# A change to a kernel

A Trainium2 kernel in raw Bass. Each change is traced through the code before it is run; then its result is given, and at the end why.

## The inputs

From the reference program:

~~~python
kernel_name = 'mk_hybrid_d1_jaxref_r8_df8f7e'
~~~

The reference program's inputs, by name, type and shape:

~~~text
L0_attn_a_hidden_state: float32 [4, 512, 128]
L0_attn_a_Wq: float32 [128, 32]
L0_attn_a_bq: float32 [32]
L0_attn_a_Wk: float32 [128, 32]
L0_attn_a_bk: float32 [32]
L0_attn_a_Wv: float32 [128, 32]
L0_attn_a_bv: float32 [32]
L0_attn_a_Wg: float32 [128, 32]
L0_attn_a_bg: float32 [32]
L0_attn_a_Wo: float32 [32, 128]
L0_attn_a_bo: float32 [128]
L0_attn_b_in_proj_w: float32 [128, 512]
L0_attn_b_conv_w: float32 [256, 4]
L0_attn_b_conv_b: float32 [256]
L0_attn_b_x_proj_w: float32 [256, 40]
L0_attn_b_dt_proj_w: float32 [8, 256]
L0_attn_b_dt_proj_b: float32 [256]
L0_attn_b_A_log: float32 [256, 16]
L0_attn_b_D_skip: float32 [256]
L0_attn_b_out_proj_w: float32 [256, 128]
L0_ffn_Wqkv: float32 [6, 128, 3072]
L0_ffn_q_scale: float32 [6, 64]
L0_ffn_k_scale: float32 [6, 64]
L0_ffn_Wo: float32 [6, 1024, 128]
L0_ffn_ln_g: float32 [6, 128]
L0_ffn_ln_b: float32 [6, 128]
L0_ffn_W1: float32 [6, 128, 682]
L0_ffn_b1: float32 [6, 682]
L0_ffn_W2: float32 [6, 341, 128]
L0_ffn_b2: float32 [6, 128]
~~~

## The kernel

This version passes the check below. Parts that the changes do not touch are left out, as marked.

~~~python
import numpy as np
import concourse.bass as bass
from concourse import mybir
from contextlib import ExitStack
F32 = mybir.dt.float32
F32R = mybir.dt.float32r
BF16 = mybir.dt.bfloat16
I32 = mybir.dt.int32
ALU = mybir.AluOpType
ACT = mybir.ActivationFunctionType
AX = mybir.AxisListType
P = 128
B, T, D = 4, 512, 128
EPS = 1e-5
DEPTH, HEADS, DH, WIN = 6, 16, 64, 32
INNER = HEADS * DH
HP = HEADS // 2
QK_SCALE = 8.0
DI = int(D * 4 * 2 / 3)
DT_TILES = [(0, 128), (128, 128), (256, DI - 256)]
TILES = T // P
WPT = P // WIN
CH = 512
NCH = 3 * INNER // CH
HC = CH // DH
QKC = 2 * INNER // CH
WQ = 3 * INNER // 4
PHASE = DEPTH * B
RSQ_K = 8.0 / 3.0
RSQ_C = (2.0 * RSQ_K ** 3) ** 2
MAGIC = 0x5F3759DF
MASKED = -1e30
NVEC = 9
GK = 32
RING = 4
NST, DIN, RANK, CONV = 16, 256, 8, 4
XPW = RANK + 2 * NST
SHIFT = 2 * (CONV - 1)
LOG1P = [float(c) for c in np.polynomial.chebyshev.Chebyshev.interpolate(
    lambda e: np.log1p(e) / e, 9, domain=[0, 1]).convert(kind=np.polynomial.Polynomial).coef]
def cnt(it, per_unit, j, k=0):
    return it * (TILES * per_unit) + (per_unit * j + k)
def wait(eng, sem, value):
    if isinstance(value, int) and value <= 0:
        return
    eng.wait_ge(sem, value)
def build(nc, a):
    ctx = ExitStack()
    with ctx:
        def sb(name, shape, dt=F32):
            return ctx.enter_context(nc.sbuf_tensor(name, shape, dt))
        def sem(name):
            return ctx.enter_context(nc.semaphore(name))
        xm = sb("x_main", [P, B, T])
        xf = sb("x_ffn", [P, B, T + 1])
# ... lines 56 to 62 left out
        CONSTS = ((ident, "ident"), (center, "center"), (mean, "mean"), (onehot, "onehot"), (maskrow, "maskrow"))
# ... lines 64 to 69 left out
        psum = ctx.enter_context(nc.psum_tensor("psum", [P, 8, CH], F32))
# ... lines 71 to 80 left out
        lnc_mm, lnx_ev, lnv_mm, lnstd_done, ln_rs, ln_diag_done, ln_spread = (
            sem(n) for n in ("lnc_mm", "lnx_ev", "lnv_mm", "lnstd_done", "ln_rs", "ln_diag_done", "ln_spread"))
# ... lines 83 to 88 left out
        def fsb(name, shape, dt=F32):
            return fctx.enter_context(nc.sbuf_tensor(name, shape, dt))
# ... lines 91 to 100 left out
            m["xh"] = fsb("xs_hi", [P, 2, P], F32R)
            m["xl"] = fsb("xs_lo", [P, 2, P], F32R)
# ... lines 103 to 191 left out
        S = {n: sem(n) for n in (
# ... lines 193 to 198 left out
        ln_done = [sem("ln0_done"), S["stream"], sem("ln2_done"), sem("ln3_done")]
# ... lines 200 to 203 left out
                nc.tensor.wait_ge(S["xs_lo"], cnt(it, 1, u, 1))
                nc.tensor.wait_ge(S["wconv"], layer * B + B)
# ... lines 206 to 215 left out
            nc.tensor.matmul(proj_ps[c % 2], xl, wh, start=False, stop=True).then_inc(S["qkv_mm"], 1)
        def pe_qk_t(it, u, after, groups):
            for g in groups:
                nc.tensor.wait_ge(S["rot_done"], cnt(it, QKC, u, g + 1))
                if g >= 2:
                    nc.tensor.wait_ge(S["qkT_ev"], cnt(it, 4, u, g - 1))
                elif after:
                    nc.tensor.wait_ge(S["pT_ev"], cnt(it, 2, u - 2, g + 1))
                for i in range(4):
                    last = nc.tensor.transpose(tr_ps[g % 2][:, i * P:(i + 1) * P],
                                               m["qk"][:, u % 2, (4 * g + i) * P:(4 * g + i + 1) * P],
                                               ident[:, :])
                last.then_inc(S["qkT_mm"], 1)
# ... lines 229 to 241 left out
        def pe_scores(it, u, half):
            t = u % TILES
            if half == 0:
                nc.tensor.wait_ge(S["qkT_ev"], cnt(it, 4, u, 4))
                for g in range(2):
                    wait(nc.tensor, S["exp1_done" if g else "sub_done"], cnt(it, 1, u))
                    nc.tensor.matmul(s_ps[g], onehot[64 * g:64 * g + 64, 1 if t == 0 else 0, :],
                                     maskrow[64 * g:64 * g + 64, :], start=True, stop=False,
# ... lines 250 to 261 left out
        def pe_pv(it, u, half):
            for hp in range(4 * half, 4 * half + 4, 2):
                for w in range(WPT):
                    for j in range(2):
                        for par in range(2):
# ... lines 267 to 272 left out
                            if half == 1 and hp == 6 and w == WPT - 1 and j == 1:
                                last.then_inc(S["o_mm"], 1)
        def pe_pv_ready(it, u, mlp):
            nc.tensor.wait_ge(vp_sem[u % 2], it * 512 + 256 * (u // 2 + 1))
            nc.tensor.wait_ge(S["pT_ev"], cnt(it, 2, u, 2))
            wait(nc.tensor, S["d1_ev"], cnt(it, 1, u))
            if mlp:
                pe_pv_banks(it - 1, u)
        def pe_pv_banks(e, u):
            if u == 0:
                nc.tensor.wait_ge(S["xc_ev"], 2 * (e + 1))
                nc.tensor.wait_ge(S["logv_done"], e + 1)
            elif u == 1:
                nc.tensor.wait_ge(S["h_done"], 2 * e + 1)
            elif u == 2:
                nc.tensor.wait_ge(S["hidden_done"], e + 1)
            else:
                nc.tensor.wait_ge(S["stream"], B + e + 1)
        def pe_wo(it, u):
            t = u % TILES
            if t == 0:
                nc.tensor.wait_ge(S["wo_in"], ((it + u // TILES) // B + 1) * 16)
            nc.tensor.wait_ge(S["oT_ev"], cnt(it, 2, u, 2))
            for hp in range(HP):
                last = nc.tensor.matmul(o_ps[0][:, 0:P], m["wo"][:, hp, :], m["ot"][:, hp, :],
                                        start=(hp == 0), stop=(hp == HP - 1))
            last.then_inc(S["d1_mm"], 1)
        def pe_center(e):
            nc.tensor.wait_ge(S["d1_ev"], cnt(e, 1, TILES))
            nc.tensor.matmul(o_ps[0], center[:, :], xf[:, e % B, 0:T], start=True, stop=True).then_inc(S["d2_mm"], 1)
        def pe_var(e):
            nc.tensor.wait_ge(S["xc_ev"], 2 * (e + 1))
            nc.tensor.matmul(o_ps[1], mean[:, :], ln_sq[:, :], start=True, stop=True).then_inc(S["d3_mm"], 1)
# ... lines 306 to 318 left out
        def pe_down(e, added_):
            nc.tensor.wait_ge(S["d1_ev"], added_)
            nc.tensor.wait_ge(S["w2_in"], (e // B + 1) * 32)
            nc.tensor.wait_ge(S["hidden_done"], e + 1)
            for j, (_, n) in enumerate(DT_TILES):
                last = nc.tensor.matmul(o_ps[0], m["w2"][:n, j, :], m["h"][:n, j, :], start=(j == 0), stop=(j == 2))
            last.then_inc(S["d5_mm"], 1)
        def pe_body(it, mlp, ahead):
            for u in range(TILES):
                added_ = cnt(it, 1, u)
# ... lines 329 to 388 left out
        def act_square(it, u, c):
            nc.scalar.wait_ge(S["qkv_mm"], cnt(it, NCH, u, c + 1))
            wait(nc.scalar, S["red_done"], cnt(it, QKC, u, c - 1))
            nc.scalar.activation(m["sq"][:, c % 2, :], proj_ps[c % 2], ACT.Square).then_inc(S["sq_done"], 1)
        def act_v(it, u, c):
            nc.scalar.wait_ge(S["qkv_mm"], cnt(it, NCH, u, QKC + c + 1))
            if c == 0:
                wait(nc.scalar, vp_sem[u % 2], it * 512 + 256 * (u // 2))
                wait(nc.scalar, vp_sem[(u + 1) % 2], it * 512 + 256 * ((u - 1) // 2 + 1))
            nc.scalar.activation(
                m["v"][:, u % 2, :, 256 * c:256 * c + 256].rearrange("p a (i e) -> p i a e", e=DH),
                proj_ps[c % 2].rearrange("p (i a e) -> p i a e", a=2, e=DH), ACT.Copy).then_inc(S["v_ev"], 1)
        def act_out_t(it, u):
            nc.scalar.wait_ge(S["o_mm"], cnt(it, 2, u, 2))
            wait(nc.scalar, S["d1_mm"], cnt(it, 1, u))
            for g in range(2):
                nc.scalar.activation(m["ot"][:, 4 * g:4 * g + 4, :], o_ps[g].rearrange("p (i q) -> p i q", i=4), ACT.Copy)\
                    .then_inc(S["oT_ev"], 1)
        def act_qk_t(it, u, groups):
            t = u % TILES
            wait(nc.scalar, S["s_mm"], cnt(it, 2, u))
            for g in groups:
                nc.scalar.wait_ge(S["qkT_mm"], cnt(it, 4, u, g + 1))
                hp = 4 * (g % 2)
                out = (m["qt"][:, hp:hp + 4, :] if g < 2
                       else m["kt"][:, hp:hp + 4, WIN + t * P:WIN + (t + 1) * P])
                nc.scalar.activation(out, tr_ps[g % 2].rearrange("p (i q) -> p i q", i=4), ACT.Copy)\
                    .then_inc(S["qkT_ev"], 1)
        def act_probs_t(it, u):
            for g in range(2):
                nc.scalar.wait_ge(S["pT_mm"], cnt(it, 2, u, g + 1))
                wait(nc.scalar, S["o_mm"], cnt(it, 2, u - 1, 2))
                nc.scalar.activation(m["pt"][:, 4 * g:4 * g + 4, :], tr_ps[g].rearrange("p (i q) -> p i q", i=4),
                                     ACT.Copy).then_inc(S["pT_ev"], 1)
        def act_exp_odd(it, u):
            nc.scalar.wait_ge(S["max_done"], cnt(it, 1, u, 1))
            wait(nc.scalar, S["pT_mm"], cnt(it, 2, u))
            wait(nc.scalar, S["den_done"], cnt(it, 1, u))
            for hp in range(HP):
                last = nc.scalar.activation(m["p"][:, hp, 1, :], s_ps[1][:, 2 * WIN * hp:2 * WIN * (hp + 1)], ACT.Exp,
                                            bias=m["mx"][:, 1, hp:hp + 1],
                                            accum_out=m["den"][:, 1, hp:hp + 1])
            last.then_inc(S["exp1_done"], 1)
        def act_exp_even(it, u):
            nc.scalar.wait_ge(S["sub_done"], cnt(it, 1, u, 1))
            nc.scalar.activation(m["p"][:, :, 0, :], m["p"][:, :, 0, :], ACT.Exp)\
                .then_inc(S["exp0_done"], 1)
        def act_center(e):
            nc.scalar.wait_ge(S["d2_mm"], e + 1)
            wait(nc.scalar, S["xn1"], e)
            nc.scalar.activation(ln_xc[:, :], o_ps[0], ACT.Copy).then_inc(S["xc_ev"], 1)
            wait(nc.scalar, S["d5_mm"], e)
            nc.scalar.activation(ln_sq[:, :], o_ps[0], ACT.Square).then_inc(S["xc_ev"], 1)
        def act_rstd(e):
            nc.scalar.wait_ge(S["d3_mm"], e + 1)
            wait(nc.scalar, S["hidden_done"], e)
            nc.scalar.activation(ln_rstd[:, :], o_ps[1], ACT.Ln, bias=eps_t[:, :]).then_inc(S["logv_done"], 1)
            nc.scalar.wait_ge(S["logv_done"], e + 1)
            nc.scalar.activation(ln_rstd[:, :], ln_rstd[:, :], ACT.Exp, scale=-0.5).then_inc(S["rstd_done"], 1)
        def act_gelu(e, j):
            n = DT_TILES[j][1]
            nc.scalar.wait_ge(S["d4_mm"], 3 * e + j + 1)
            if j == 0:
                nc.scalar.wait_ge(S["vec_in"], (e // B + 1) * 16)
            if j == 0:
                wait(nc.scalar, S["hidden_done"], e)
            if j == 2:
                nc.scalar.wait_ge(S["h_done"], 2 * e + 1)
            nc.scalar.activation(m["gl"][:n, j % 2, :], o_ps[1][:n, :], ACT.Gelu,
                                 bias=m["vec"][:n, 5 + j:6 + j]).then_inc(S["gelu_done"], 1)
        def act_body(it, mlp, ahead):
            for u in range(TILES):
                proj, nxt = ahead or u + 2 < TILES, ahead or u + 1 < TILES
                if nxt:
                    act_qk_t(it, u + 1, (0, 1))
                if proj:
                    act_square(it, u + 2, 2)
                if nxt:
                    act_qk_t(it, u + 1, (2, 3))
                if proj:
                    act_square(it, u + 2, 3)
                if mlp and u == 0:
                    act_center(it - 1)
                if mlp and u in (1, 2):
                    act_gelu(it - 1, u - 1)
                act_probs_t(it, u)
                if proj:
                    act_v(it, u + 2, 0)
                if mlp and u == 0:
                    act_rstd(it - 1)
                if mlp and u == 2:
                    act_gelu(it - 1, 2)
                if mlp and u in (1, 2):
                    nc.scalar.preload_act_table_set("natural_log_exp_and_others")
                if proj:
                    act_v(it, u + 2, 1)
                if ahead or u + 3 < TILES:
                    act_square(it, u + 3, 0)
                if nxt:
                    act_exp_odd(it, u + 1)
                    act_exp_even(it, u + 1)
                act_out_t(it, u)
                if ahead or u + 3 < TILES:
                    act_square(it, u + 3, 1)
        def act_ffn(first):
            last = first + PHASE - 1
            for u in range(2):
                for c in range(QKC):
                    act_square(first, u, c)
                for c in range(2):
                    act_v(first, u, c)
            act_qk_t(first, 0, range(4))
            nc.scalar.preload_act_table_set("natural_log_exp_and_others")
            act_exp_odd(first, 0)
            act_exp_even(first, 0)
            act_square(first, 2, 0)
            act_square(first, 2, 1)
            act_body(first, False, True)
            if first == 0:
                act_body(1, True, True)
            with nc.scalar.Fori(max(first + 1, 2), last) as it:
                act_body(it, True, True)
            act_body(last, True, False)
            act_center(last)
            act_rstd(last)
            for j in range(3):
                act_gelu(last, j)
        V = nc.vector
        def dve_xs(it, u):
            t, b = u % TILES, (it + u // TILES) % B
            wait(V, S["qkv_mm"], cnt(it, NCH, u - 1))
            V.wait_ge(S["stream"], it + u // TILES + 1)
            src = xf[:, b, t * P:(t + 1) * P]
            V.tensor_scalar(m["xh"][:, u % 2, :], src, 1.0, None, ALU.mult).then_inc(S["xs_hi"], 1)
            V.wait_ge(S["xs_hi"], cnt(it, 1, u, 1))
            V.tensor_tensor(m["xl"][:, u % 2, :], src, m["xh"][:, u % 2, :].bitcast(F32), ALU.subtract)\
                .then_inc(S["xs_lo"], 1)
        def dve_tables(layer, half):
            V.wait_ge(S["qks_in"], (layer + 1) * 16)
            tiles = slice(2 * half, 2 * half + 2)
            wait(V, S["m_done"], (layer * B - 1) * (TILES * QKC) + (2 * half + 2) * QKC)
            V.tensor_tensor(m["rots"][:, tiles, :], m["rot"][:, tiles, :],
                            m["qks"][:, :].unsqueeze(1).to_broadcast([P, 2, 4 * DH]), ALU.mult)\
                .then_inc(S["rots_done"], 1)
        def dve_rotate(layer, j, u, chunks):
            it, t = layer * B + j, u % TILES
            if t % 2 == 0 and chunks[0] == 0:
                V.wait_ge(S["rots_done"], 2 * layer + (2 * ((j + u // TILES) // B) + t // 2 + 1))
            for c in chunks:
                o = 2 * DH * (c // 2)
                ps = proj_ps[c % 2].rearrange("p (h e) -> p h e", e=DH).unsqueeze(1).to_broadcast([P, 2, HC, DH])
                cos_sin = m["rots"][:, t, o:o + 2 * DH].rearrange("p (a e) -> p a e", a=2).unsqueeze(2)\
                    .to_broadcast([P, 2, HC, DH])
                V.wait_ge(S["sq_done"], cnt(it, QKC, u, c + 1))
                wait(V, S["add_done"], cnt(it, QKC, u, c - 1))
                V.tensor_tensor(m["mm"][:, c % 2, :, :].rearrange("p a (h e) -> p a h e", e=DH), ps, cos_sin, ALU.mult)\
                    .then_inc(S["m_done"], 1)
                V.tensor_reduce(m["ss"][:, HC * c:HC * c + HC],
                                m["sq"][:, c % 2, :].rearrange("p (h e) -> p h e", e=DH), AX.X, ALU.add)\
                    .then_inc(S["red_done"], 1)
        SEED, STEPS = 6, 4
        def dve_rnorm(it, u):
            n = [0]
            def link(ins):
                n[0] += 1
                ins.then_inc(S["seed"], 1)
                if n[0] < SEED:
                    V.wait_ge(S["seed"], cnt(it, SEED, u, n[0]))
            ss, hs, y, t_ = m["ss"][:, :], m["hs"][:, :], m["ny"][:, :], m["nt"][:, :]
            V.wait_ge(S["red_done"], cnt(it, QKC, u, QKC))
            wait(V, S["newton"], cnt(it, STEPS, u))
            link(V.tensor_scalar(hs, ss, 1e-24, -RSQ_C, ALU.max, ALU.mult))
            link(V.tensor_scalar(y.bitcast(I32), hs.bitcast(I32), -0.5, float(MAGIC - 2 ** 30), ALU.mult, ALU.add))
            link(V.tensor_tensor(t_, y, y, ALU.mult))
            link(V.tensor_tensor(ss, t_, hs, ALU.mult))
            link(V.scalar_tensor_tensor(t_, ss, 10.0 / 3.0, ss, ALU.add, ALU.mult))
            link(V.scalar_tensor_tensor(y, t_, 5.0, y, ALU.add, ALU.mult))
        def dve_softmax_in(it, u):
            V.wait_ge(S["s_mm"], cnt(it, 2, u, 2))
            wait(V, S["exp1_done"], cnt(it, 1, u))
            V.tensor_reduce(m["mx"][:, :, :], psum[:, 4:6, :].rearrange("p g (h k) -> p g h k", k=2 * WIN), AX.X, ALU.max,
                            negate=True).then_inc(S["max_done"], 1)
            V.wait_ge(S["max_done"], cnt(it, 1, u, 1))
            wait(V, S["pT_mm"], cnt(it, 2, u))
            wait(V, S["den_sum"], cnt(it, 1, u))
            V.tensor_tensor(m["p"][:, :, 0, :], s_ps[0].rearrange("p (h k) -> p h k", k=2 * WIN),
                            m["mx"][:, 0, :].unsqueeze(2).to_broadcast([P, HP, 2 * WIN]), ALU.add)\
                .then_inc(S["sub_done"], 1)
        def dve_den(it, u):
            V.wait_ge(S["exp0_done"], cnt(it, 1, u, 1))
            wait(V, S["den_done"], cnt(it, 1, u))
            V.tensor_reduce(m["den"][:, 0, :], m["p"][:, :, 0, :], AX.X, ALU.add).then_inc(S["den_sum"], 1)
            V.wait_ge(S["den_sum"], cnt(it, 1, u, 1))
            V.wait_ge(S["exp1_done"], cnt(it, 1, u, 1))
            wait(V, S["pn_done"], cnt(it, 2, u - 1))
            V.reciprocal(m["rden"][:, u % 2, :, :], m["den"][:, :, :]).then_inc(S["den_done"], 1)
        def stream(b):
            return ((slice(0, 64), xf[0:64, b, 0:T]), (slice(64, 128), xf[64:128, b, 1:1 + T]))
        def dve_wo(it, u):
            b, at = (it + u // TILES) % B, u % TILES * P
            V.wait_ge(S["d1_mm"], cnt(it, 1, u, 1))
            low, high = xf[0:64, b, at:at + P], xf[64:128, b, 1 + at:1 + at + P]
            V.tensor_tensor(low, o_ps[0][0:64, 0:P], low, ALU.add)
            V.tensor_tensor(high, o_ps[0][64:128, 0:P], high, ALU.add).then_inc(S["d1_ev"], 1)
        def dve_norm(e):
            V.wait_ge(S["vec_in"], (e // B + 1) * 16)
            V.wait_ge(S["rstd_done"], e + 1)
            wait(V, S["d4_mm"], 3 * e)
            V.scalar_tensor_tensor(m["xn"][:, :], ln_xc[:, :], m["vec"][:, 0:1], ln_rstd[:, :], ALU.mult, ALU.mult)\
                .then_inc(S["xn1"], 1)
            V.wait_ge(S["xn1"], e + 1)
            V.tensor_scalar(m["xn"][:, :], m["xn"][:, :], m["vec"][:, 1:2], None, ALU.add).then_inc(S["xn2"], 1)
        def dve_hidden(e, j):
            n = DT_TILES[j][1]
            V.wait_ge(S["gelu_done"], 3 * e + j + 1)
            wait(V, S["d5_mm"], e)
            V.scalar_tensor_tensor(m["h"][:n, j, :], o_ps[0][:n, :], m["vec"][:n, 2 + j:3 + j], m["gl"][:n, j % 2, :],
                                   ALU.add, ALU.mult).then_inc(S["hidden_done" if j == 2 else "h_done"], 1)
        def dve_down(e):
            V.wait_ge(S["d5_mm"], e + 1)
            V.wait_ge(S["d1_ev"], cnt(e, 1, TILES))
            for rows, x in stream(e % B):
                last_ = V.scalar_tensor_tensor(x, o_ps[0][rows, :], m["vec"][rows, 8:9], x, ALU.add, ALU.add)
            last_.then_inc(S["stream"], 1)
        def dve_body(layer, j, mlp, ahead, more):
            it = layer * B + j
            for u in range(TILES):
                proj, nxt, prev = ahead or u + 2 < TILES, ahead or u + 1 < TILES, mlp or u > 0
                if proj:
                    dve_rotate(layer, j, u + 2, (0,))
                dve_den(it, u)
                if proj:
                    dve_rotate(layer, j, u + 2, (1,))
                if prev:
                    dve_wo(it, u - 1)
                if ahead or u + 3 < TILES:
                    dve_xs(it, u + 3)
                if proj:
                    dve_rotate(layer, j, u + 2, (2, 3))
                if mlp and u == 2:
                    dve_hidden(it - 1, 1)
                if proj:
                    dve_rnorm(it, u + 2)
                if mlp and u == 1:
                    dve_hidden(it - 1, 0)
                if mlp and u == 3:
                    dve_down(it - 1)
                if mlp and u == 2:
                    dve_hidden(it - 1, 2)
                if nxt:
                    dve_softmax_in(it, u + 1)
                if mlp and u == 0:
                    dve_norm(it - 1)
                if u == 0 and more:
                    dve_weights(it)
                if u == 0 and ahead and j == B - 1:
                    dve_tables(layer + 1, 0)
                if u == 2 and ahead and j == B - 1:
                    dve_tables(layer + 1, 1)
        def dve_weights(it):
            k = it + B
            par, at = (k // 4) % 2, (k % 4) * WQ
            V.wait_ge(S["wstaged"], (k + 1) * 16)
            hi = m["wh"][:, par, bass.ds(at, WQ)]
            V.tensor_scalar(hi, m["wst"][:, 0, :], 1.0, None, ALU.mult).then_inc(S["whi_done"], 1)
            V.wait_ge(S["whi_done"], k + 1)
            V.tensor_tensor(m["wl"][:, par, bass.ds(at, WQ)], m["wst"][:, 0, :], hi.bitcast(F32), ALU.subtract)\
                .then_inc(S["wconv"], 1)
        def dve_ffn(first):
            last, layer = first + PHASE - 1, first // B
            dve_tables(layer, 0)
            dve_tables(layer, 1)
            dve_xs(first, 0)
            dve_xs(first, 1)
            dve_rotate(layer, 0, 0, range(QKC))
            dve_rnorm(first, 0)
            dve_xs(first, 2)
            dve_rotate(layer, 0, 1, range(QKC))
            dve_rnorm(first, 1)
            dve_softmax_in(first, 0)
            for j in range(B):
                dve_body(layer, j, j > 0, True, True)
            with nc.vector.Fori(layer + 1, layer + DEPTH - 1) as l:
                for j in range(B):
                    dve_body(l, j, True, True, True)
            for j in range(B):
                dve_body(layer + DEPTH - 1, j, True, j < B - 1, j < B - 1 or first == 0)
            dve_wo(last, 3)
            dve_norm(last)
            for j in range(3):
                dve_hidden(last, j)
            dve_down(last)
        G = nc.gpsimd
        def pool_newton(it, u):
            n = [0]
            def link(ins):
                n[0] += 1
                ins.then_inc(S["newton"], 1)
                G.wait_ge(S["newton"], cnt(it, STEPS, u, n[0]))
            y, t_ = m["ny"][:, :], m["nt"][:, :]
            G.wait_ge(S["seed"], cnt(it, SEED, u, SEED))
            wait(G, S["rot_done"], cnt(it, QKC, u - 1))
            link(G.tensor_tensor(t_, y, y, ALU.mult))
            link(G.tensor_tensor(t_, t_, m["hs"][:, :], ALU.mult))
            link(G.tensor_tensor(t_, t_, rsq_3kk[:, :], ALU.add))
            link(G.tensor_tensor(m["rn"][:, u % 2, :], y, t_, ALU.mult))
        def pool_probs(it, u):
            G.wait_ge(S["den_done"], cnt(it, 1, u, 1))
            for par in range(2):
                p = m["p"][:, :, par, :]
                G.tensor_tensor(p, p, m["rden"][:, u % 2, par, :].unsqueeze(2).to_broadcast([P, HP, 2 * WIN]), ALU.mult).then_inc(S["pn_done"], 1)
        def pool_rotate(it, u, norm):
            qk = m["qk"][:, u % 2, :]
            wait(G, S["qkT_mm"], cnt(it, 4, u - 1))
            for c in range(QKC):
                G.wait_ge(S["m_done"], cnt(it, QKC, u, c + 1))
                half = "p (h a e) -> p h a e"
                cos = m["mm"][:, c % 2, 0, :].rearrange(half, a=2, e=DH // 2)
                sin = m["mm"][:, c % 2, 1, :].rearrange(half, a=2, e=DH // 2)
                G.tensor_tensor(qk[:, c * CH:(c + 1) * CH].rearrange(half, a=2, e=DH // 2), cos, sin[:, :, ::-1, :], ALU.add)\
                    .then_inc(S["add_done"], 1)
                if norm and c == 0:
                    pool_probs(it, u - 2)
            pool_newton(it, u)
            for c in range(QKC):
                G.wait_ge(S["add_done"], cnt(it, QKC, u, c + 1))
                part = qk[:, c * CH:(c + 1) * CH].rearrange("p (h e) -> p h e", e=DH)
                G.tensor_tensor(part, part, m["rn"][:, u % 2, HC * c:HC * c + HC].unsqueeze(2)
                                .to_broadcast([P, HC, DH]), ALU.mult).then_inc(S["rot_done"], 1)
        def pool_ffn(first):
            last = first + PHASE - 1
            G.wait_ge(zeroed, 3)
            for u in range(2):
                pool_rotate(first, u, False)
            with nc.gpsimd.Fori(first, last) as it:
                for u in range(TILES):
                    pool_rotate(it, u + 2, True)
            for u in range(TILES):
                if u + 2 < TILES:
                    pool_rotate(last, u + 2, True)
                else:
                    pool_probs(last, u)
        SP = nc.sync
        def sp_pairs(it, u):
            t = u % TILES
            SP.wait_ge(S["v_ev"], cnt(it, 2, u, 2))
            wait(SP, S["o_mm"], (it * TILES + (u - 1)) * 2)
            for par in range(2):
                for half in range(2):
                    for w in range(WPT):
                        slot, src_w = u % 2, w if half else w - 1
                        if src_w < 0:
                            slot, src_w = ((u - 1) % 2, WPT - 1) if t else (slot, 0)
                        at = 64 * par + 32 * half
                        SP.dma_start(m["vp"][at:at + WIN, u % 2, w, :],
                                     m["v"][WIN * src_w:WIN * src_w + WIN, slot, par, :])\
                            .then_inc(vp_sem[u % 2], 16)
        def sp_weights(k):
            wait(SP, S["wconv"], k)
            SP.dma_start(m["wst"][:, 0, :], a["Wqkv"][(k // 4) % DEPTH, :, bass.ds((k % 4) * WQ, WQ)])\
                .then_inc(S["wstaged"], 16)
        def sp_scales(layer):
            wait(SP, S["rots_done"], 2 * layer)
            SP.dma_start(m["qks"][:, :], a["qk_scale"][layer % DEPTH, :, :].to_broadcast([P, 4 * DH]))\
                .then_inc(S["qks_in"], 16)
        def sp_wo(layer):
            wait(SP, S["d1_mm"], layer * B * TILES)
            SP.dma_start(m["wo"][:, :, :], a["Wo"][layer % DEPTH, :, :].rearrange("(h p) n -> p h n", p=P))\
                .then_inc(S["wo_in"], 16)
        def sp_w1(layer):
            wait(SP, S["d4_mm"], 3 * B * layer)
            SP.dma_start(m["w1"][:, :], a["W1"][layer % DEPTH, :, :]).then_inc(S["w1_in"], 16)
        def sp_w2(layer):
            l = layer % DEPTH
            wait(SP, S["d5_mm"], layer * B)
            SP.dma_start(m["w2"][:, 0:2, :], a["W2"][l, 0:2 * P, :].rearrange("(j p) n -> p j n", p=P))\
                .then_inc(S["w2_in"], 16)
            SP.dma_start(m["w2"][0:DI - 2 * P, 2, :], a["W2"][l, 2 * P:DI, :]).then_inc(S["w2_in"], 16)
            SP.wait_ge(S["stream"], B + layer * B)
            SP.dma_start(m["vec"][:, :], a["vectors"][l, :, :]).then_inc(S["vec_in"], 16)
        def sp_ffn(first):
# ... lines 770 to 774 left out
            for u in range(2):
                sp_pairs(first, u)
            def body(layer, j, fetch, ahead, more, scales):
                it = layer * B + j
                for u in range(TILES):
# ... lines 780 to 814 left out
        def act_ln(stage):
            n = stage * B
            for b in range(B):
                nc.scalar.wait_ge(lnc_mm, n + b + 1)
                if stage % 2:
                    for rows, x in stream(b):
                        last = nc.scalar.activation(x, psum[rows, b, :], ACT.Copy)
                    last.then_inc(lnx_ev, 1)
                else:
                    nc.scalar.activation(xf[:, b, 1:1 + T], psum[:, b, :], ACT.Copy).then_inc(lnx_ev, 1)
                if b >= 3:
                    nc.scalar.wait_ge(lnv_mm, n + b - 2)
                nc.scalar.activation(hidden[:, b % 3, :], psum[:, b, :], ACT.Square).then_inc(lnx_ev, 1)
            for b in range(B):
                nc.scalar.wait_ge(lnv_mm, n + b + 1)
                nc.scalar.activation(ln_cols[:, 0, b, :], psum[:, B + b, 0:TILES], ACT.Sqrt, bias=eps_t[:, :])\
                    .then_inc(lnstd_done, 1)
        def dve_ln(stage):
            n = stage * B
            def scale(b):
                V.wait_ge(ln_spread, n + b + 1)
                if stage % 2:
                    for rows, x in stream(b):
                        last = V.tensor_tensor(x, x, psum[rows, B + b, :], ALU.mult)
                    last.then_inc(ln_done[stage], 1)
                else:
                    V.tensor_tensor(xf[:, b, 1:1 + T], xf[:, b, 1:1 + T], psum[:, B + b, :], ALU.mult)\
                        .then_inc(ln_done[stage], 1)
            for b in range(B):
                V.wait_ge(lnstd_done, n + b + 1)
# ... lines 845 to 854 left out
        def dve_add(stage):
            V.wait_ge(S["stream"], B + PHASE * stage)
            for b in range(B):
                for rows, x in stream(b):
                    last = V.tensor_tensor(xm[rows, b, :], xm[rows, b, :], x, ALU.add)
                last.then_inc(x_ready, 1)
        GLA_IN = (("w", "gla_w"), ("b", "gla_b"), ("wo", "gla_wo"), ("bo", "gla_bo"), ("pick", "gla_pick"))
        def sp_gla(sp):
            for dst, name in GLA_IN:
                sp.dma_start(gb[dst][:], a[name]).then_inc(gs["in"], 16)
        def pe_gla():
            nc.tensor.wait_ge(gs["in"], 16 * len(GLA_IN))
            nc.tensor.wait_ge(ln_done[0], B)
            banks = [proj_ps[0], proj_ps[1], tr_ps[0], tr_ps[1]]
            for j in range(4):
# ... lines 870 to 876 left out
            def gather(v, r):
                nc.tensor.wait_ge(gs["sq"], v + 1)
                nc.tensor.wait_ge(gs["gather_sel"], v + 1)
                nc.tensor.matmul(s_ps[0], gb["gather"][:, r, :], gb["sq"][:, r, :], start=False, stop=False)\
                    .then_inc(gs["sum_mm"], 1)
            def spread(v, r, first=False):
                nc.tensor.wait_ge(gs["spread_sel"], v + 1)
                if not first:
                    nc.tensor.wait_ge(gs["kv"], v - 1)
                nc.tensor.matmul(proj_ps[r % 2], gb["spread"][:, r, :, :].rearrange("p b k -> p (b k)"), gb["v"][:, :],
                                 start=True, stop=True).then_inc(gs["vb_mm"], 1)
# ... lines 888 to 893 left out
            for v in range(GK - RING, GK):
                if v + 2 < GK:
                    spread(v + 2, (v + 2) % RING)
                gather(v, v % RING)
            nc.tensor.matmul(s_ps[0], gb["zero"][:, :], gb["v"][:, :], start=False, stop=True).then_inc(gs["sum_mm"], 1)
            nc.tensor.wait_ge(gs["o_ev"], 1)
            for b in range(B):
# ... lines 901 to 904 left out
        def act_gla():
            nc.scalar.wait_ge(gs["in"], 16 * len(GLA_IN))
            banks = [proj_ps[0], proj_ps[1], tr_ps[0], tr_ps[1]]
            for j, (dst, func) in enumerate((("q", ACT.Identity), ("k", ACT.Sigmoid), ("g", ACT.Sigmoid),
                                             ("v", ACT.Identity))):
                nc.scalar.wait_ge(gs["proj_mm"], j + 1)
                nc.scalar.activation(gb[dst][:, :], banks[j], func, bias=gb["b"][:, j:j + 1]).then_inc(gs["proj_ev"], 1)
            def select(v, r, first=False):
                if not first:
                    nc.scalar.wait_ge(gs["vb_mm"], v - (RING - 1))
                nc.scalar.activation(gb["spread"][:, r, :, :],
                                     ident[:, :].rearrange("p (b v) -> p b v", v=GK)[:, :, bass.ds(v, 1)]
                                     .to_broadcast([P, B, GK]), ACT.Copy).then_inc(gs["spread_sel"], 1)
                if not first:
                    nc.scalar.wait_ge(gs["sum_mm"], v - (RING - 1))
                nc.scalar.activation(gb["gather"][:, r, :], gb["pick"][:, bass.ds(4 * (GK - 1) - 4 * v, P)], ACT.Copy)\
                    .then_inc(gs["gather_sel"], 1)
# ... lines 922 to 927 left out
            nc.scalar.wait_ge(gs["sum_mm"], GK + 1)
            nc.scalar.activation(gb["o"][:, :], s_ps[0], ACT.Copy).then_inc(gs["o_ev"], 1)
        def dve_gla():
            V.memset(gb["zero"][:, :], 0.0).then_inc(gs["zero"], 1)
            V.wait_ge(gs["proj_ev"], 4)
            def one(v, r, first=False):
                V.wait_ge(gs["vb_mm"], v + 1)
                if not first:
                    V.wait_ge(gs["st"], v - (RING - 1))
                V.tensor_tensor(gb["kv"][:, r, :], proj_ps[r % 2], gb["k"][:, :], ALU.mult).then_inc(gs["kv"], 1)
                V.wait_ge(gs["kv"], v + 1)
                if not first:
                    V.wait_ge(gs["sq"], v - (RING - 1))
                V.tensor_tensor_scan(gb["st"][:, r, :], gb["g"][:, :], gb["kv"][:, r, :], 0.0, ALU.mult, ALU.add)\
                    .then_inc(gs["st"], 1)
# ... lines 943 to 951 left out
        def pool_gla():
            G.wait_ge(gs["proj_ev"], 4)
            def one(v, r, first=False):
                G.wait_ge(gs["st"], v + 1)
                if not first:
                    G.wait_ge(gs["sum_mm"], v - (RING - 1))
                G.tensor_tensor(gb["sq"][:, r, :], gb["st"][:, r, :], gb["q"][:, :], ALU.mult).then_inc(gs["sq"], 1)
            for r in range(RING):
                one(r, r, True)
            with nc.gpsimd.Fori(1, GK // RING) as i:
                for r in range(RING):
                    one(RING * i + r, r)
        MB_IN = (("win", "mb_in_w"), ("conv", "mb_conv"), ("cols", "mb_cols"), ("xw", "mb_x_w"), ("dtw", "mb_dt_w"),
                 ("alog", "mb_alog"), ("wout", "mb_out_w"), ("part", "mb_part"), ("bc", "mb_bc_pick"))
        def sp_mamba(sp):
            sp.wait_ge(x_ready, 3 * B)
            for dst, name in MB_IN:
                sp.dma_start(mb[dst][:], a[name]).then_inc(ms["in"], 16)
        def pe_mamba():
            T_ = nc.tensor
# ... lines 972 to 995 left out
                def spread(n):
                    if n >= 2:
                        T_.wait_ge(ms["bu"], 32 * b + 2 * (n - 1))
                        T_.wait_ge(ms["c_ev"], 16 * b + (n - 1))
                    T_.matmul(psum[:, n % 2, :], mb["bc"][:, n, :], mb["parts"][:, :], start=True, stop=True)\
                        .then_inc(ms["b_mm"], 1)
                    T_.matmul(psum[:, 2 + n % 2, :], mb["bc"][:, NST + n, :], mb["parts"][:, :], start=True, stop=True)\
                        .then_inc(ms["c_mm"], 1)
# ... lines 1004 to 1023 left out
        def act_mamba():
            A_ = nc.scalar
            A_.wait_ge(ms["in"], len(MB_IN) * 16)
            A_.activation(mb["a"][:, :, :], mb["alog"][:, :, :], ACT.Exp).then_inc(ms["a1"], 1)
            def batch(b, first):
                A_.wait_ge(ms["in_mm"], 4 * b + 2)
                if not first:
                    A_.wait_ge(ms["conv"], 8 * b)
                A_.activation(mb["xp"][:, :, SHIFT:], psum[:, 0:2, :], ACT.Copy).then_inc(ms["x_ev"], 1)
                A_.wait_ge(ms["in_mm"], 4 * b + 4)
                if not first:
                    A_.wait_ge(ms["yo"], 4 * b)
                A_.activation(mb["zs"][:, :, :], psum[:, 2:4, :], ACT.Silu).then_inc(ms["z_ev"], 1)
                A_.wait_ge(ms["conv"], 8 * b + 8)
                for j in range(2):
                    last = A_.activation(mb["u"][:, j, :], mb["cv"][:, j, :], ACT.Silu, bias=mb["cols"][:, j, 0:1])
                last.then_inc(ms["u_ev"], 1)
                A_.wait_ge(ms["xd_mm"], b + 1)
                if not first:
                    A_.wait_ge(ms["dt_mm"], b)
                    A_.wait_ge(ms["split"], 6 * b)
                A_.activation(mb["xd"][:, :], psum[0:3 * XPW, 6, :], ACT.Copy).then_inc(ms["xd_ev"], 1)
                A_.wait_ge(ms["dt_ev"], b + 1)
                A_.activation(mb["ab"][:, :, :], mb["y"][:, :, :], ACT.Abs).then_inc(ms["abs"], 1)
                A_.wait_ge(ms["abs"], b + 1)
                A_.activation(mb["e"][:, :, :], mb["ab"][:, :, :], ACT.Exp, scale=-1.0).then_inc(ms["exp"], 1)
                A_.wait_ge(ms["poly"], (len(LOG1P) + 2) * b + (len(LOG1P) + 2))
                A_.wait_ge(ms["a2"], 1)
                for n in range(NST):
                    for j in range(2):
                        if not (first and n < 2):
                            A_.wait_ge(ms["h"], 32 * b + 2 * n + j - 3)
                        A_.activation(mb["da"][:, n % 2, j, :], mb["dl"][:, j, :], ACT.Exp, scale=mb["a"][:, j, n:n + 1])\
                            .then_inc(ms["da"], 1)
                    A_.wait_ge(ms["c_mm"], 16 * b + n + 1)
                    if not (first and n < 2):
                        A_.wait_ge(ms["hc"], 32 * b + 2 * (n - 1))
                    A_.activation(mb["c"][:, n % 2, :], psum[:, 2 + n % 2, :], ACT.Copy).then_inc(ms["c_ev"], 1)
            batch(0, True)
            with A_.Fori(1, B) as b:
                batch(b, False)
        def dve_mamba():
            V.wait_ge(ms["in"], len(MB_IN) * 16)
            V.memset(mb["xp"][:, :, 0:SHIFT], 0.0).then_inc(ms["zero"], 1)
            V.wait_ge(ms["a1"], 1)
            V.tensor_scalar(mb["a"][:, :, :], mb["a"][:, :, :], -1.0, None, ALU.mult).then_inc(ms["a2"], 1)
            V.wait_ge(ms["zero"], 1)
            NP_ = len(LOG1P) + 2
            def batch(b, first):
# ... lines 1073 to 1075 left out
                for k in range(CONV):
                    for j in range(2):
                        src, tap = mb["xp"][:, j, k:k + T], mb["conv"][:, j, k:k + 1]
                        if k == 0:
                            V.tensor_scalar(mb["cv"][:, j, :], src, tap, None, ALU.mult).then_inc(ms["conv"], 1)
                        else:
                            V.wait_ge(ms["conv"], 8 * b + (2 * (k - 1) + j + 1))
# ... lines 1083 to 1094 left out
                V.wait_ge(ms["split"], 6 * b + 1)
                V.tensor_tensor(mb["r1"][:, :], mb["xd"][:, :], mb["hi"][:, :], ALU.subtract).then_inc(ms["split"], 1)
                V.wait_ge(ms["split"], 6 * b + 2)
                V.tensor_copy(mb["mid"][:, :], mb["r1"][:, :]).then_inc(ms["split"], 1)
                V.tensor_scalar(mb["pa"][:, :], mb["hi"][:, :], part[:, 0:1], None, ALU.mult)
                V.wait_ge(ms["split"], 6 * b + 3)
                V.tensor_tensor(mb["r2"][:, :], mb["r1"][:, :], mb["mid"][:, :], ALU.subtract).then_inc(ms["split"], 1)
                V.wait_ge(ms["split"], 6 * b + 4)
                V.scalar_tensor_tensor(mb["pb"][:, :], mb["mid"][:, :], part[:, 1:2], mb["pa"][:, :], ALU.mult, ALU.add)\
# ... lines 1104 to 1110 left out
                e, pl = mb["e"][:, :, :], mb["pl"][:, :, :]
                V.tensor_scalar(pl, e, LOG1P[-1], None, ALU.mult).then_inc(ms["poly"], 1)
                for i, c in enumerate(LOG1P[-2::-1]):
                    V.wait_ge(ms["poly"], NP_ * b + (i + 1))
# ... lines 1115 to 1155 left out
            def batch(b, first):
                for n in range(NST):
                    G.wait_ge(ms["c_ev"], 16 * b + n + 1)
                    for j in range(2):
                        k = 2 * n + j
                        G.wait_ge(ms["h"], 32 * b + k + 1)
                        if not (first and n < 2):
                            G.wait_ge(ms["y_mm"], 32 * b + k - 3)
                        G.tensor_tensor(mb["hc"][:, n % 2, j, :], mb["h"][:, n % 2, j, :], mb["c"][:, n % 2, :], ALU.mult)\
                            .then_inc(ms["hc"], 1)
# ... lines 1166 to 1216 left out
        def _(act):
            act.wait_ge(zeroed, 3)
            act_ln(0)
            act_gla()
            act_ln(1)
            act_ffn(0)
            act_ln(2)
            act_mamba()
            act_ln(3)
            act_ffn(PHASE)
            for g in range(B):
                act.wait_ge(out_tr, g + 1)
                nc.scalar.activation(xrows[:, 4 * g:4 * g + 4, :], tr_ps[g % 2].rearrange("p (i c) -> p i c", i=4),
                                     ACT.Copy).then_inc(out_ev, 1)
        def dve_ffn_start(n, stage):
            V.memset(m["kt"][:, :, 0:WIN], 0.0).then_inc(zeroed, 1)
            V.wait_ge(rot_in, 16 * n)
            V.wait_ge(ln_done[stage], B)
            V.wait_ge(zeroed, 3 + n)
        @block.vector
        def _(dve):
            V.memset(xf[:, :, 0:1], 0.0).then_inc(zeroed, 1)
            V.memset(eps_t[:, :], EPS).then_inc(zeroed, 1)
            V.memset(rsq_3kk[:, :], 3.0 * RSQ_K ** 2).then_inc(zeroed, 1)
# ... lines 1241 to 1260 left out
        def _(pool):
            pool_gla()
            pool_ffn(0)
            pool_mamba()
            pool_ffn(PHASE)
def constants():
# ... lines 1267 to 1276 left out
    def two(x, y):
        return np.concatenate([x, y], -1)
# ... lines 1279 to 1288 left out
    onehot[:WIN] = np.tile(np.eye(WIN), (1, WPT))[:, None, :]
# ... lines 1290 to 1299 left out
    return {"gla_pick": pick, "mb_part": part, "mb_bc_pick": bc.astype(bf), "rot": np.ascontiguousarray(rot), "maskrow": np.tile(maskrow.reshape(64, CH), (2, 1)).astype(bf),
            "onehot": np.tile(onehot, (2, 1, 1)).astype(bf), "ident": np.eye(P, dtype=np.float32),
            "center": (np.eye(P) - 1.0 / P).astype(np.float32), "mean": np.full((P, P), 1.0 / P, np.float32)}
def layout(inputs):
# ... lines 1304 to 1313 left out
    for j, (at, n) in enumerate(DT_TILES):
# ... lines 1315 to 1318 left out
    def chan(x):
        return x.reshape(2, P, -1).transpose(1, 0, 2)
    g = {n: f["L0_attn_a_" + n] for n in ("Wq", "bq", "Wk", "bk", "Wv", "bv", "Wg", "bg", "Wo", "bo")}
    r["gla_w"] = np.stack([g["Wq"], g["Wk"], g["Wg"], g["Wv"]], 1)
    r["gla_b"] = np.tile(np.stack([g["bq"], g["bk"], g["bg"], g["bv"]], 1), (B, 1))
# ... lines 1324 to 1338 left out
def kernel(**inputs):
# ... lines 1340 to 1345 left out
    tensors = {name[3:]: nc.dram_tensor(name, value.shape, mybir.dt.from_np(value.dtype), kind="ExternalInput").ap()
               for name, value in arrays.items()}
    tensors["out"] = nc.dram_tensor("out_x", (B, T, D), F32, kind="ExternalOutput").ap()
# ... lines 1349 to 1352 left out
~~~

## The check

Each version is built for the chip and then run in the instruction-level simulator with its race detector on. The run must end, and the outputs must be finite and agree with the reference within bounds. A version can fail by a data race, a semaphore race, a deadlock, NaN or inf, wrong values, a read of memory that it has not written, or a refusal by the build. The simulator fills memory that was never written with NaN and refuses most reads of bytes that still belong to an earlier tile. The race detector takes semaphore waits and drains, with what follows from them, as order. Queue order serves between TensorE's matmuls and transposes, except in the row-tile case below; on another engine it does not order a compute instruction's write after an earlier compute instruction's read, whatever the distance. It also counts as data races, when nothing orders them, two engines on one PSUM bank and 32-partition quadrant, reads included; two matmuls from different row tiles of one tiling mode into one bank and quadrant; and two Pool instructions in which different Q7 cores both read or both write the same 16 partitions, the cores being counted from each operand's start partition. A wait on an engine's compute instruction covers its earlier compute instructions. Most reads of SBUF or PSUM bytes last written under another tensor's name are refused, padding included.

## Change 1, to the kernel above

~~~diff
--- before.py
+++ after.py
@@ -456,9 +456,22 @@
                 nc.scalar.wait_ge(S["h_done"], 2 * e + 1)
             nc.scalar.activation(m["gl"][:n, j % 2, :], o_ps[1][:n, :], ACT.Gelu,
                                  bias=m["vec"][:n, 5 + j:6 + j]).then_inc(S["gelu_done"], 1)
-        def act_body(it, mlp, ahead):
+        def act_xs(it, u):
+            t, b = u % TILES, (it + u // TILES) % B
+            wait(nc.scalar, S["qkv_mm"], cnt(it, NCH, u - 1))
+            nc.scalar.wait_ge(S["stream"], it + u // TILES + 1)
+            nc.scalar.activation(m["xh"][:, u % 2, :], xf[:, b, t * P:(t + 1) * P], ACT.Copy).then_inc(S["xs_hi"], 1)
+        def act_weights(it):
+            k = it + B
+            nc.scalar.wait_ge(S["wstaged"], (k + 1) * 16)
+            nc.scalar.activation(m["wh"][:, (k // 4) % 2, bass.ds((k % 4) * WQ, WQ)], m["wst"][:, 0, :], ACT.Copy)\
+                .then_inc(S["whi_done"], 1)
+        def act_body(layer, j, mlp, ahead, more):
+            it = layer * B + j
             for u in range(TILES):
                 proj, nxt = ahead or u + 2 < TILES, ahead or u + 1 < TILES
+                if ahead or u + 3 < TILES:
+                    act_xs(it, u + 3)
                 if nxt:
                     act_qk_t(it, u + 1, (0, 1))
                 if proj:
@@ -476,6 +489,8 @@
                     act_v(it, u + 2, 0)
                 if mlp and u == 0:
                     act_rstd(it - 1)
+                if u == 0 and more:
+                    act_weights(it)
                 if mlp and u == 2:
                     act_gelu(it - 1, 2)
                 if mlp and u in (1, 2):
@@ -492,37 +507,34 @@
                     act_square(it, u + 3, 1)
         def act_ffn(first):
             last = first + PHASE - 1
+            act_xs(first, 0)
+            act_xs(first, 1)
             for u in range(2):
                 for c in range(QKC):
                     act_square(first, u, c)
                 for c in range(2):
                     act_v(first, u, c)
+                if u == 0:
+                    act_xs(first, 2)
             act_qk_t(first, 0, range(4))
             nc.scalar.preload_act_table_set("natural_log_exp_and_others")
             act_exp_odd(first, 0)
             act_exp_even(first, 0)
             act_square(first, 2, 0)
             act_square(first, 2, 1)
-            act_body(first, False, True)
-            if first == 0:
-                act_body(1, True, True)
-            with nc.scalar.Fori(max(first + 1, 2), last) as it:
-                act_body(it, True, True)
-            act_body(last, True, False)
+            layer = first // B
+            for j in range(B):
+                act_body(layer, j, j > 0, True, True)
+            with nc.scalar.Fori(layer + 1, layer + DEPTH - 1) as l:
+                for j in range(B):
+                    act_body(l, j, True, True, True)
+            for j in range(B):
+                act_body(layer + DEPTH - 1, j, True, j < B - 1, j < B - 1 or first == 0)
             act_center(last)
             act_rstd(last)
             for j in range(3):
                 act_gelu(last, j)
         V = nc.vector
-        def dve_xs(it, u):
-            t, b = u % TILES, (it + u // TILES) % B
-            wait(V, S["qkv_mm"], cnt(it, NCH, u - 1))
-            V.wait_ge(S["stream"], it + u // TILES + 1)
-            src = xf[:, b, t * P:(t + 1) * P]
-            V.tensor_scalar(m["xh"][:, u % 2, :], src, 1.0, None, ALU.mult).then_inc(S["xs_hi"], 1)
-            V.wait_ge(S["xs_hi"], cnt(it, 1, u, 1))
-            V.tensor_tensor(m["xl"][:, u % 2, :], src, m["xh"][:, u % 2, :].bitcast(F32), ALU.subtract)\
-                .then_inc(S["xs_lo"], 1)
         def dve_tables(layer, half):
             V.wait_ge(S["qks_in"], (layer + 1) * 16)
             tiles = slice(2 * half, 2 * half + 2)
@@ -610,7 +622,7 @@
             for rows, x in stream(e % B):
                 last_ = V.scalar_tensor_tensor(x, o_ps[0][rows, :], m["vec"][rows, 8:9], x, ALU.add, ALU.add)
             last_.then_inc(S["stream"], 1)
-        def dve_body(layer, j, mlp, ahead, more):
+        def dve_body(layer, j, mlp, ahead):
             it = layer * B + j
             for u in range(TILES):
                 proj, nxt, prev = ahead or u + 2 < TILES, ahead or u + 1 < TILES, mlp or u > 0
@@ -621,26 +633,22 @@
                     dve_rotate(layer, j, u + 2, (1,))
                 if prev:
                     dve_wo(it, u - 1)
-                if ahead or u + 3 < TILES:
-                    dve_xs(it, u + 3)
                 if proj:
                     dve_rotate(layer, j, u + 2, (2, 3))
+                if mlp and u == 1:
+                    dve_hidden(it - 1, 0)
                 if mlp and u == 2:
                     dve_hidden(it - 1, 1)
+                if mlp and u == 3:
+                    dve_down(it - 1)
                 if proj:
                     dve_rnorm(it, u + 2)
-                if mlp and u == 1:
-                    dve_hidden(it - 1, 0)
-                if mlp and u == 3:
-                    dve_down(it - 1)
                 if mlp and u == 2:
                     dve_hidden(it - 1, 2)
                 if nxt:
                     dve_softmax_in(it, u + 1)
                 if mlp and u == 0:
                     dve_norm(it - 1)
-                if u == 0 and more:
-                    dve_weights(it)
                 if u == 0 and ahead and j == B - 1:
                     dve_tables(layer + 1, 0)
                 if u == 2 and ahead and j == B - 1:
@@ -658,21 +666,18 @@
             last, layer = first + PHASE - 1, first // B
             dve_tables(layer, 0)
             dve_tables(layer, 1)
-            dve_xs(first, 0)
-            dve_xs(first, 1)
             dve_rotate(layer, 0, 0, range(QKC))
             dve_rnorm(first, 0)
-            dve_xs(first, 2)
             dve_rotate(layer, 0, 1, range(QKC))
             dve_rnorm(first, 1)
             dve_softmax_in(first, 0)
             for j in range(B):
-                dve_body(layer, j, j > 0, True, True)
+                dve_body(layer, j, j > 0, True)
             with nc.vector.Fori(layer + 1, layer + DEPTH - 1) as l:
                 for j in range(B):
-                    dve_body(l, j, True, True, True)
+                    dve_body(l, j, True, True)
             for j in range(B):
-                dve_body(layer + DEPTH - 1, j, True, j < B - 1, j < B - 1 or first == 0)
+                dve_body(layer + DEPTH - 1, j, True, j < B - 1)
             dve_wo(last, 3)
             dve_norm(last)
             for j in range(3):
@@ -697,7 +702,18 @@
             for par in range(2):
                 p = m["p"][:, :, par, :]
                 G.tensor_tensor(p, p, m["rden"][:, u % 2, par, :].unsqueeze(2).to_broadcast([P, HP, 2 * WIN]), ALU.mult).then_inc(S["pn_done"], 1)
-        def pool_rotate(it, u, norm):
+        def pool_xs(it, u):
+            t, b = u % TILES, (it + u // TILES) % B
+            G.wait_ge(S["xs_hi"], cnt(it, 1, u, 1))
+            G.tensor_tensor(m["xl"][:, u % 2, :], xf[:, b, t * P:(t + 1) * P], m["xh"][:, u % 2, :].bitcast(F32),
+                            ALU.subtract).then_inc(S["xs_lo"], 1)
+        def pool_weights(it):
+            k = it + B
+            at = bass.ds((k % 4) * WQ, WQ)
+            G.wait_ge(S["whi_done"], k + 1)
+            G.tensor_tensor(m["wl"][:, (k // 4) % 2, at], m["wst"][:, 0, :], m["wh"][:, (k // 4) % 2, at].bitcast(F32),
+                            ALU.subtract).then_inc(S["wconv"], 1)
+        def pool_rotate(it, u, norm, xs):
             qk = m["qk"][:, u % 2, :]
             wait(G, S["qkT_mm"], cnt(it, 4, u - 1))
             for c in range(QKC):
@@ -709,25 +725,38 @@
                     .then_inc(S["add_done"], 1)
                 if norm and c == 0:
                     pool_probs(it, u - 2)
+                if xs and c == 1:
+                    pool_xs(it, u + 1)
             pool_newton(it, u)
             for c in range(QKC):
                 G.wait_ge(S["add_done"], cnt(it, QKC, u, c + 1))
                 part = qk[:, c * CH:(c + 1) * CH].rearrange("p (h e) -> p h e", e=DH)
                 G.tensor_tensor(part, part, m["rn"][:, u % 2, HC * c:HC * c + HC].unsqueeze(2)
                                 .to_broadcast([P, HC, DH]), ALU.mult).then_inc(S["rot_done"], 1)
+        def pool_body(layer, j, ahead, more):
+            it = layer * B + j
+            for u in range(TILES):
+                if ahead or u + 2 < TILES:
+                    pool_rotate(it, u + 2, True, ahead or u + 3 < TILES)
+                else:
+                    pool_probs(it, u)
+                if u == 0 and more:
+                    pool_weights(it)
         def pool_ffn(first):
-            last = first + PHASE - 1
+            layer = first // B
             G.wait_ge(zeroed, 3)
-            for u in range(2):
-                pool_rotate(first, u, False)
-            with nc.gpsimd.Fori(first, last) as it:
-                for u in range(TILES):
-                    pool_rotate(it, u + 2, True)
-            for u in range(TILES):
-                if u + 2 < TILES:
-                    pool_rotate(last, u + 2, True)
-                else:
-                    pool_probs(last, u)
+            pool_xs(first, 0)
+            pool_xs(first, 1)
+            pool_rotate(first, 0, False, False)
+            pool_xs(first, 2)
+            pool_rotate(first, 1, False, False)
+            for j in range(B):
+                pool_body(layer, j, True, True)
+            with nc.gpsimd.Fori(layer + 1, layer + DEPTH - 1) as l:
+                for j in range(B):
+                    pool_body(l, j, True, True)
+            for j in range(B):
+                pool_body(layer + DEPTH - 1, j, j < B - 1, j < B - 1 or first == 0)
         SP = nc.sync
         def sp_pairs(it, u):
             t = u % TILES
~~~

### Trace

1. Hunks in order.
- `act_xs` and `act_weights` are new on ScalarE. They write `m["xh"]` and `m["wh"]`, read `xf` and `m["wst"]`, wait on `qkv_mm`, `stream` and `wstaged`, and raise `xs_hi` and `whi_done`. `act_body` takes `(layer, j, mlp, ahead, more)`.
- `act_body` calls `act_xs(it, u + 3)` at its top and `act_weights(it)` at u == 0.
- `act_ffn` gains three leading `act_xs` calls and loops over layers with four bodies each.
- `dve_xs` is removed. `dve_body` loses its xs and weights calls, and `dve_hidden(.., 0)` and `dve_down` move before `dve_rnorm`.
- `dve_ffn` loses its `dve_xs` calls.
- `pool_xs` and `pool_weights` are new on GpSimd. They write `m["xl"]` and `m["wl"]` and raise `xs_lo` and `wconv`.
- `pool_rotate` takes `xs`; `pool_body` is new and `pool_ffn` is restructured.

2. Operand legality. `act_xs` is an SBUF-to-SBUF `ACT.Copy`; `pool_xs` has two SBUF inputs and an SBUF output, with no PSUM. GpSimd cannot access PSUM, and neither new Pool operation asks it to. The dynamic `bass.ds((k % 4) * WQ, WQ)` and `(k // 4) % 2` are the expressions `dve_weights` formed inside its own `Fori`. WQ is 768, and the last slice starts at 2304 and ends at 3072, inside the width. No new buffer appears.

3. Do the bodies number correctly? In phase 0 the leading bodies are it = 0..3, `Fori(1, 5)` gives l = 1..4 with it = 4..19, and the tail has 20..23. On ScalarE, `mlp` is false only at it = 0, `ahead` is false only at 23, and `more` holds throughout because `first == 0`. Phase 1 starts at layer 6, with it = 24..47. `more` is false only for it = 47. Pool and DVE have the same sets.

4. Counts of `xs_hi`: the prologue raises tiles 0, 1, 2. Body 0 raises 3, 4, 5, 6. The final body raises only u = 0, tile 3. That makes 96 tiles per phase. Pool does 0, 1, 2 in its prologue, then `pool_xs(it, u + 1)` inside rotate(u + 2), hence U + 3, and at the last body only for U = 0. The counts agree.

5. Can the prologue lock? `act_xs(0, 0)` has waits -6 (skipped) and `stream >= 1`; `act_xs(0, 1)` has 0 (skipped). Pool does xl 0 and 1 before `pool_rotate(0)`, so projection 0 can start. ScalarE squares tile 0 while DVE raises `red_done` and `m_done`, and Pool raises `add_done`. `act_xs(0, 2)` waits `qkv_mm >= 6`, which `act_v(0, 0, 1)` has already awaited. Pool reaches `pool_xs(0, 2)` after the newton for tile 0, fed by `dve_rnorm(first, 0)`. The printed waits give no cycle.

6. Steady state, it = 8, U = 1: `act_xs(8, 4)` waits `qkv_mm >= 6 * (32 + 3)` = 210, tiles through local 2, awaited by `act_v` in the previous body. `stream >= 8 + 1 + 1` = 10 needs B + 6, i.e. `dve_down(5)`, which runs in body 6. Pool's `pool_xs` needs `m_done` for tile 3 chunks 0 and 1, which DVE produces in body U = 1 before its softmax wait. `act_square(8, 4, 0)` can follow. No cycle shows; the body of `pe_body` is left out.

7. Slot reuse: is `xh[u % 2]` overwritten while in use? The wait `cnt(it, NCH, u - 1)` covers tile u - 2's last matmul. PE waits `xs_lo` for that tile first, so Pool's read has ended as well. Pool's write of `xl` inherits this through `xs_hi`. Closed.

8. The shifted stream: `dve_wo` at u writes `xf[64:128, b, 1 + at:1 + at + P]`, which includes the first column of tile u + 1. Can that overtake the moved read? `dve_wo(it, u)` waits `d1_mm`; PE waits `oT_ev` from `act_out_t(it, u)`. Ahead of it on ScalarE is `act_v(it, u + 2, ...)`, which waits for matmuls that needed `xs_lo` of tile u + 2. Both reads of tile u + 1 are therefore over. In the final body, u = 2 needs tile 3, awaited at u = 1. Closed by `qkv_mm`.

9. Weights: ScalarE writes `wh` for k = it + 4 after `act_v(it, 2, 0)`, past all projections of layer l - 1 that used the parity. `pool_weights` waits `whi_done >= k + 1`, and its `wconv` frees `wst` in `sp_weights`. ScalarE's own read is covered by that same `whi_done`. Initial conversions are in left-out lines.

10. Phase entry, first = 0. Who scales `xf` before `act_xs(0, 0)`? `ln_done[1]` is `S["stream"]`, and `dve_ln(1)` increments it once per batch. `stream >= 1` orders batch 0, and `it + u // TILES + 1` = 2 orders batch 1. Closed for this entry.

11. Phase entry, first = 24. `stream` then holds 4 from LN 1 plus 24 from `dve_down`: 28. `ln_done[3]` is a different semaphore, `ln3_done`. `act_xs(24, 0)` waits `qkv_mm >= cnt(24, 6, -1)` = 570, while phase 0 left 576, and `stream >= 25`, already 28. Neither waits for LN 3.

12. Does ScalarE's own preceding code order it? The block runs `act_ln(3)` then `act_ffn(PHASE)`. `act_ln` ends with `Sqrt` into `ln_cols`, raising `lnstd_done`; its waits are `lnc_mm` and `lnv_mm` only. DVE starts after `V.wait_ge(lnstd_done, n + b + 1)` and in `scale(b)` waits `ln_spread`, then executes `V.tensor_tensor(x, x, psum[rows, B + b, :], ALU.mult)` over both halves of `xf[:, b]`. The spread comes after ScalarE's standard deviation. Finishing the four Sqrts waits on no printed scale result.

13. The removed block had an order here: `dve_xs` ran on DVE after `dve_ffn_start`, which contains `V.wait_ge(ln_done[stage], B)`. That wait remains on DVE but holds neither ScalarE nor Pool. `act_xs(24, 0)` reads `xf[:, 0, 0:128]` while DVE may be writing those bytes. Pool's `zeroed >= 3` was met in phase 0, and its `xs_hi` wait adds only ScalarE's order, so `pool_xs(24, 0)` reads `xf` unordered too. Engines run independently, per the Trainium skill's "Trainium Architecture — The Big Picture"; only semaphores join them.

14. Remaining place: the moved `dve_hidden(it - 1, 0)` and `dve_down` before `dve_rnorm`. At u = 3 `dve_down` waits `d5_mm`, fed by hidden 2 at u = 2. Its `d1_ev` condition for batch e was met by `dve_wo(it, -1)`. No fault shows there.

15. Weighing: the first phase holds on the printed lines. At the second phase's entry the ScalarE read of `xf` is unordered with LN 3's DVE write on every schedule, since the `stream` count is stale by construction. Unscaled values could also alter the result, but the race detector should report first. The left-out LN lines could only help by an extra wait before the last Sqrt. The forecast is a data race on `x_ffn`.

Verdict before the run: it fails with a data race (chance of passing: 6 in 100).

### Result

The version failed with a data race.

~~~text
RaceCondition: Single-core race (core 0)
WRITE(x_ffn) without proper synchronization with prior op READ(x_ffn) which is Pool instruction #1630, but this WRITE is only synchronized with Pool instructions through #1629.
Prior Instruction I-26530 :  PL TensorTensor wait:S[xs_hi]>=97 out=[dt.float32r@xs_lo_set:[[256, 128], [1, 128]]] in=[dt.float32@x_ffn_set:[[2052, 128], [1, 128]], dt.float32@xs_hi_set:[[256, 128], [1, 128]]] op=AluOpType.subtract  update:S[xs_lo]++1
Current Instruction I-21224 : DVE TensorTensor wait:S[ln_spread]>=13 out=[dt.float32@x_ffn_set:[[2052, 64], [1, 512]]] in=[dt.float32@x_ffn_set:[[2052, 64], [1, 512]], dt.float32@psum_set+2048:[[4096, 64], [1, 512]]] op=AluOpType.mult 
~~~

## Trying a fix

Step 13 found it: xs_hi >= 97 marks pool_xs(24, 0), and ln_spread >= 13 marks the batch 0 scale of dve_ln(3). act_ffn must wait for ln_done; ScalarE is the right place, because Pool inherits the order through xs_hi.

~~~diff
--- before.py
+++ after.py
@@ -508,4 +508,5 @@
         def act_ffn(first):
             last = first + PHASE - 1
+            nc.scalar.wait_ge(ln_done[3 if first else 1], B)
             act_xs(first, 0)
             act_xs(first, 1)
~~~

The wait puts all four scalings before act_xs, and xs_hi carries that order to pool_xs. It should not lock: act_ln has already issued every Sqrt that DVE needs for the scaling. At first = 0 it reads stream >= 4, reached by LN 1. The failed run got through phase 0 up to tile 97, so the moved work is largely exercised. A fault in phase 1 that the race hid remains the main risk. Chance of passing: 88 in 100.

The patched version passed the check.

The pass confirms that order on `ln_done` was missing. The patch cures it, though not run on a chip, and keeps every moved conversion. At `first = 0` it adds order: `act_xs(0, 0)` needed `stream >= 1`, now 4. The end of `act_ln`, for odd stages, could hold the wait instead. "Phase 0 up to tile 97" is false: phase 0 has 96 tiles, and count 97 is the second phase's first.

## Why change 1 failed

The deciding rule comes from the code and the message: a wait on a semaphore carries only what its raiser has waited for or done. In the passing kernel `dve_xs` ran on DVE behind `V.wait_ge(ln_done[stage], B)`. A chip could be harmed too: the Trainium skill's "Trainium Architecture — The Big Picture" calls unsynchronised access between engines a real hazard, and early reads would take unscaled values.

The trace in hindsight. The forecast was right. Steps 11 to 13 decided it. Step 13 names the very read reported; step 15 puts the ScalarE read first, a pair the message does not show but with the same cause.

Step 6 says 210 was "awaited by `act_v` in the previous body". That holds only if "body" means the U step before, where `act_v(8, 2, 1)` at U = 0 awaits 210. It is false of the body it = 7, whose last one, `act_v(7, 5, 1)`, awaits only 204.

Step 1 is false where it gives `act_ffn` three leading `act_xs` calls: two lead, and `act_xs(first, 2)` comes after tile 0's squares and `act_v` calls, as step 5 has it.

Step 6's absence of a cycle rested partly on left-out `pe_body`, and step 12 partly on left-out LN lines. The patched version's pass settles the deadlock doubts of steps 5, 6 and 14.

To carry over. When a read moves to another engine, list the waits the old engine had already made at each phase entry. Compute whether the semaphore counts that travel with the read are stale there, as `stream` was at the second entry.
